# Rescheduling the next batch's projection work (turns, products and copies out of PSUM) inside the head loops of the second layer

A Trainium2 kernel in raw Bass, reviewed for correctness before it was run.

## The reference

~~~python
import numpy as np
import jax
import jax.numpy as jnp
def _softmax(x, axis=-1):
    return jax.nn.softmax(x, axis=axis)
def _gelu(x):
    return jax.nn.gelu(x, approximate=True)
def _silu(x):
    return jax.nn.silu(x)
def _sigmoid(x):
    return jax.nn.sigmoid(x)
def _layernorm(x, axis=-1, eps=1e-5):
    m = jnp.mean(x, axis=axis, keepdims=True)
    v = jnp.var(x, axis=axis, keepdims=True)
    return (x - m) / jnp.sqrt(v + eps)
def _scatter_add(tgt, idx, src, axis=0):
    return tgt.at[idx].add(src)
def _segment_sum(src, seg, n):
    return jax.ops.segment_sum(src, seg, n)
kernel_name = 'mk_adj_resnorm_d2_adj_256_4917a7'
def setup_inputs(seed: int = 0):
    np.random.seed(seed)
    _w = jnp.asarray
    def _rec_inputs():
        import jax
        import jax.numpy as jnp
        _gk = jax.random.key(seed)
        x = -0.0002928 + 1 * jax.random.normal(jax.random.fold_in(_gk, 1), (8, 2048, 256), jnp.float32)
        _a = jax.random.bernoulli(jax.random.fold_in(_gk, 2), 0.00390625, (2048, 2048))
        _a = jnp.logical_or(_a, jnp.swapaxes(_a, -1, -2))
        _a = jnp.logical_or(_a, jnp.eye(2048, dtype=bool))
        adj = _a.astype(jnp.int32)
        return x, adj
    x, adj = _rec_inputs()
    def _L0_gnn_setup():
        import jax, jax.numpy as jnp
        import numpy as np
        ALPHA = 0.2
        NEG_INF = -1000000000000.0
        key = jax.random.key(seed)
        k1, k2, k3, k4, k5 = jax.random.split(key, 5)
        B, N, C_in, C_out = (8, 2048, 256, 256)
        inp = jax.random.normal(k1, (B, N, C_in), dtype=jnp.float32)
        adj = jax.random.randint(k2, (N, N), 0, 2, dtype=jnp.int32)
        limit = 1.414 * np.sqrt(6.0 / (C_in + C_out))
        W1 = jax.random.uniform(k3, (C_in, C_out), jnp.float32, -limit, limit)
        W2 = jax.random.uniform(k4, (C_in, C_out), jnp.float32, -limit, limit)
        W3 = jax.random.uniform(k5, (C_in, C_out), jnp.float32, -limit, limit)
        return {'inp': inp, 'adj': adj, 'W1': W1, 'W2': W2, 'W3': W3}
    _L0_gnn_all = _L0_gnn_setup()
    _L0_gnn_in = {k: v for k, v in _L0_gnn_all.items() if k in ('W1', 'W2', 'W3', )}
    del _L0_gnn_all
    def _L1_gnn_setup():
        import jax, jax.numpy as jnp
        import numpy as np
        IN_DIM = 256
        OUT_DIM = 64
        NUM_HEADS = 4
        ALPHA = 0.2
        NEG_INF = -9000000000000000.0
        key = jax.random.key(seed)
        k1, k2, k3, k4 = jax.random.split(key, 4)
        B, N = (4, 2048)
        h = jax.random.normal(k1, (B, N, IN_DIM), dtype=jnp.float32)
        adj = jax.random.randint(k2, (N, N), 0, 2, dtype=jnp.int32)
        W = jax.random.normal(k3, (IN_DIM, NUM_HEADS * OUT_DIM), dtype=jnp.float32) * (1.0 / np.sqrt(IN_DIM))
        a = jax.random.normal(k4, (2 * OUT_DIM,), dtype=jnp.float32) * (1.0 / np.sqrt(2 * OUT_DIM))
        return {'h': h, 'adj': adj, 'W': W, 'a': a}
    _L1_gnn_all = _L1_gnn_setup()
    _L1_gnn_in = {k: v for k, v in _L1_gnn_all.items() if k in ('W', 'a', )}
    del _L1_gnn_all
    return {
        "x": x,
        "adj": adj,
        "L0_gnn_W1": _L0_gnn_in["W1"],
        "L0_gnn_W2": _L0_gnn_in["W2"],
        "L0_gnn_W3": _L0_gnn_in["W3"],
        "L1_gnn_W": _L1_gnn_in["W"],
        "L1_gnn_a": _L1_gnn_in["a"],
    }
def reference(x, adj, L0_gnn_W1, L0_gnn_W2, L0_gnn_W3, L1_gnn_W, L1_gnn_a):
    import jax
    import jax.numpy as jnp
    def _L0_gnn_ref(inp, adj, W1, W2, W3):
        import jax, jax.numpy as jnp
        import numpy as np
        ALPHA = 0.2
        NEG_INF = -1000000000000.0
        h1 = jnp.einsum('bnc,cd->bnd', inp, W1)
        h2 = jnp.einsum('bnc,cd->bnd', inp, W2)
        h3 = jnp.einsum('bnc,cd->bnd', inp, W3)
        e = jnp.einsum('bnd,bmd->bnm', h1, h2)
        e = jax.nn.leaky_relu(e, ALPHA)
        e = jnp.where(adj[None, :, :] > 0, e, NEG_INF)
        attention = jax.nn.softmax(e, axis=-1)
        h_prime = jnp.einsum('bnm,bmd->bnd', attention, h3)
        return jax.nn.relu(h_prime)
    def _L1_gnn_ref(h, adj, W, a):
        import jax, jax.numpy as jnp
        import numpy as np
        IN_DIM = 256
        OUT_DIM = 64
        NUM_HEADS = 4
        ALPHA = 0.2
        NEG_INF = -9000000000000000.0
        B, N, _ = h.shape
        H, D = (NUM_HEADS, OUT_DIM)
        q = (h @ W).reshape(B, N, H, D)
        a_src, a_dst = (a[:D], a[D:])
        e_src = jnp.einsum('bnhd,d->bnh', q, a_src)
        e_dst = jnp.einsum('bnhd,d->bnh', q, a_dst)
        e = e_src[:, :, None, :] + e_dst[:, None, :, :]
        e = jnp.where(e >= 0, e, ALPHA * e)
        mask = (adj > 0)[None, :, :, None]
        e = jnp.where(mask, e, NEG_INF)
        attn = jax.nn.softmax(e, axis=2)
        h_prime = jnp.einsum('bijh,bjhd->bihd', attn, q)
        return jax.nn.elu(h_prime.reshape(B, N, H * D))
    x = _layernorm(x + _L0_gnn_ref(x, adj, L0_gnn_W1, L0_gnn_W2, L0_gnn_W3), axis=-1)
    x = _layernorm(x + _L1_gnn_ref(x, adj, L1_gnn_W, L1_gnn_a), axis=-1)
    return x
_drawn_inputs = setup_inputs
def setup_inputs(seed=0):
    import zlib
    import numpy as np
    out = dict(_drawn_inputs(seed))
    spreads = {}
    factors = {}
    for name, (base, spread) in spreads.items():
        noise = np.random.default_rng([zlib.crc32(name.encode()), seed]).standard_normal(out[name].shape)
        drawn = base * np.exp(spread * noise) if base else spread * noise
        out[name] = jnp.asarray(drawn.astype(out[name].dtype))
    for name, factor in factors.items():
        out[name] = (out[name] * factor).astype(out[name].dtype)
    return out
~~~

## The kernel before

This version passed the check below.

Parts that the change does not touch are left out, as marked.

~~~python
from contextlib import ExitStack
import concourse.bass as bass
from concourse import mybir
P = 128
F32 = mybir.dt.float32
F32R = mybir.dt.float32r
F16 = mybir.dt.float16
BF16 = mybir.dt.bfloat16
U8 = mybir.dt.uint8
I32 = mybir.dt.int32
ALU = mybir.AluOpType
ACT = mybir.ActivationFunctionType
AX = mybir.AxisListType
ALPHA = 0.2
EPS = 1e-5
MASKED = -1e30
LN_1024 = 6.931471805599453
CH = 512
TB = CH // P
HUGE = 2.0 ** 100
Q_SCALE = 2048.0
DEN_SCALE = 1024.0
# ... lines 23 to 32 left out
def build_setup(nc, st, W1, W2, W3):
    ident, w3, a_hi, a_lo = st.ident, st.w3, st.a_hi, st.a_lo
    with ExitStack() as ctx:
        w1 = ctx.enter_context(nc.sbuf_tensor("w1_rows", [P, 2, 256], F32))
        w2 = ctx.enter_context(nc.sbuf_tensor("w2_rows", [P, 2, 256], F32))
        w1T = ctx.enter_context(nc.sbuf_tensor("w1T", [P, 2, 256], F32))
        w2T = ctx.enter_context(nc.sbuf_tensor("w2T", [P, 2, 256], F32))
        turned = ctx.enter_context(nc.psum_tensor("w_turned", [P, 4, CH], F32))
        a_ps = ctx.enter_context(nc.psum_tensor("a_ps", [P, 2, CH], F32))
        w_loaded = ctx.enter_context(nc.semaphore("w_loaded"))
        ident_zero = ctx.enter_context(nc.semaphore("ident_zero"))
        ident_ready = ctx.enter_context(nc.semaphore("ident_ready"))
        w_turned = ctx.enter_context(nc.semaphore("w_turned_ready"))
        wT_ready = ctx.enter_context(nc.semaphore("wT_ready"))
        a_ready = ctx.enter_context(nc.semaphore("a_ready"))
        a_hi_ready = ctx.enter_context(nc.semaphore("a_hi_ready"))
# ... lines 49 to 91 left out
def build_dense(nc, st, x, adj, x1):
    B, N, C = x.shape
    NB = N // CH
    NT = N // P
    BLOCKS = B * NB
    SLOTS = 2 * NB
    KC = C // P
    ALL = B * NT
# ... lines 100 to 102 left out
    PREP_AT = {0: (0, 1), 1: (2,), 2: (3,), 3: ()}
    Y_AT = {0: 0, 1: 1}
    Y_SPLIT_AT = 2
    TURN_AT = {NB // 2 - 1: 0, NB // 2: 1}
    with ExitStack() as ctx:
        def sb(name, shape, dt):
            return ctx.enter_context(nc.sbuf_tensor(name, shape, dt))
        def ps(name, shape, dt=F32):
            return ctx.enter_context(nc.psum_tensor(name, shape, dt))
        def sem(name):
            return ctx.enter_context(nc.semaphore(name))
# ... lines 114 to 228 left out
        def _(pe):
# ... lines 230 to 238 left out
            def make_h3(n, k):
# ... lines 240 to 243 left out
                ins.then_inc(h3_made, 1)
            def make_y(half, slot):
                passes = [(a, xt) for a, xt in ((a_hi, xT_hi), (a_hi, xT_lo), (a_lo, xT_hi))]
                for c in range(KC):
# ... lines 248 to 253 left out
                ins.then_inc(y_made, 1)
            def make_e(tile, k, base, between=None):
                base = fresh_slot(base)
                passes = ((y_hi, xT_hi), (y_hi, xT_lo), (y_lo, xT_hi))
# ... lines 258 to 310 left out
            def step(it, masks, preps, more):
# ... lines 312 to 314 left out
                for k in range(TB):
# ... lines 316 to 324 left out
                    elif more:
                        pe.wait_ge(y_lo_full, it + 2)
                        pe.wait_ge(xT_lo_full, n + (TB if preps else 0))
                        make_e(tile + TB, 0, batch_slot(it + 1), first_turns)
                    else:
# ... lines 330 to 349 left out
        def _(act):
            def copy_xT(n, k):
                act.wait_ge(xT_turned, n + 1)
                if not (isinstance(n, int) and n < 2):
                    act.wait_ge(h3_made, n - 1)
                    act.wait_ge(xT_lo_full, n - 1)
                nc.scalar.activation(xT_raw[:, k % 2, :, :].rearrange("p c n -> p (c n)"), misc_ps[:, 0:C],
                                     ACT.Copy).then_inc(xT_raw_full, 1)
            def copy_h3(n, k, slot, pv):
                act.wait_ge(h3_made, n + 1)
                if pv is not None:
                    act.wait_ge(pv_made, pv)
                nc.scalar.activation(h3_hi[:, dynamic(slot * TB + k, 1), 0:C], misc_ps[:, 0:C],
                                     ACT.Copy).then_inc(h3_hi_full, 1)
            def copy_y(half, n):
                act.wait_ge(y_made, n + 1)
                if not (isinstance(n, int) and n < 2):
                    act.wait_ge(y_lo_full, (n - half) // 2 if isinstance(n, int) else n)
                nc.scalar.activation(y_raw[:, half, :], misc_ps[:], ACT.Copy).then_inc(y_raw_full, 1)
            def split_y(blocks):
                act.wait_ge(y_raw_full, 2 * blocks + 2)
                if not (isinstance(blocks, int) and blocks == 0):
                    act.wait_ge(e_made, NB * TB * blocks)
                nc.scalar.activation(y_hi[:], y_raw[:], ACT.Copy).then_inc(y_hi_full, 1)
            def positive_part(tile, between=None):
                for bank in range(NB):
                    act.wait_ge(e_made, NB * tile + bank + 1)
# ... lines 377 to 386 left out
            def copy_pT(tile, c):
                act.wait_ge(pT_turned, NB * tile + c + 1)
                n = NB * tile + c - NB + 1
                if not (isinstance(n, int) and n <= 0):
                    act.wait_ge(pv_made, n)
                nc.scalar.activation(pT_hi[:, c, :], pT_ps[:, c % 2, :], ACT.Copy).then_inc(pT_hi_full, 1)
            def relu(tile, k):
                act.wait_ge(rden_full, tile + 1)
# ... lines 395 to 410 left out
            def step(it, masks, preps, more):
                n = preps_before(it, preps)
                tile = TB * it
                for k in range(TB):
# ... lines 415 to 439 left out
                    if more and k in Y_AT:
                        act.wait_ge(y_made, 2 * it + 3 + Y_AT[k])
                        if Y_AT[k] == 0:
                            act.wait_ge(y_lo_full, it + 1)
                        nc.scalar.activation(y_raw[:, Y_AT[k], :], misc_ps[:], ACT.Copy).then_inc(y_raw_full, 1)
                    relu(tile + k, k)
            over_blocks(act, step)
        @block.vector
        def _(dve):
            def make_mask(n):
                dve.wait_ge(adj_full, 16 * (n + 1))
                dst = notadj[:, n, :] if isinstance(n, int) else notadj[:, dynamic(n, 1), :]
                nc.vector.tensor_scalar(dst, adj_in[:], 0.0, None, ALU.is_le).then_inc(mask_made, 1)
            def split_xT(n, k, slot, scores):
                dve.wait_ge(xT_raw_full, n + 1)
                if scores is not None:
# ... lines 456 to 461 left out
                nc.vector.tensor_tensor(lo, raw, hi.bitcast(F32), ALU.subtract).then_inc(xT_lo_full, 1)
            def split_h3(n, k, slot):
                dve.wait_ge(h3_hi_full, n + 1)
                j = slot * TB + k
# ... lines 466 to 468 left out
            def split_y(blocks):
                dve.wait_ge(y_hi_full, blocks + 1)
                nc.vector.tensor_tensor(y_lo[:], y_raw[:], y_hi[:].bitcast(F32), ALU.subtract).then_inc(y_lo_full, 1)
            def mask(tile, k, row_tile, between=None):
                if not (isinstance(tile, int) and tile < 2):
                    dve.wait_ge(pT_turned, NB * tile - NB)
# ... lines 475 to 586 left out
def build_edges(nc, st, W, a):
    NT, N = st.notadj.shape[1], st.notadj.shape[2]
    C = W.shape[0]
    KC = C // P
    D = a.shape[0] // 2
    H = C // D
    ident, notadj, adjT, edgeless, w_ext = st.ident, st.notadj, st.adjT, st.edgeless, st.w_ext
    with ExitStack() as ctx:
        def sb(name, shape, dt):
            return ctx.enter_context(nc.sbuf_tensor(name, shape, dt))
        def sem(name):
            return ctx.enter_context(nc.semaphore(name))
# ... lines 599 to 607 left out
        turned = ctx.enter_context(nc.psum_tensor("edges_turned_ps", [P, NT, P], BF16))
        degree = ctx.enter_context(nc.psum_tensor("degree", [P, N], F32))
# ... lines 610 to 637 left out
        def _(pe):
            pe.wait_ge(ident16_full, 1)
            with pe.Fori(0, NT // 2) as pair:
                for k in range(2):
                    pe.wait_ge(rows_full, 2 * pair + k + 1)
                    pe.wait_ge(rows_copied, 2 * pair + k)
                    for j in range(NT):
                        ins = nc.tensor.transpose(turned[:, j, :], edge_rows[:, k, j * P:(j + 1) * P], ident16[:])
# ... lines 646 to 653 left out
        def _(act):
            with act.Fori(0, NT) as t:
                act.wait_ge(rows_turned, t + 1)
                nc.scalar.activation(adjT[:, :, dynamic(t * P, P)], turned[:], ACT.Copy).then_inc(rows_copied, 1)
        @block.vector
        def _(dve):
# ... lines 660 to 663 left out
            with dve.Fori(0, NT // 2) as pair:
                for k in range(2):
                    dve.wait_ge(rows_turned, 2 * pair)
                    nc.vector.tensor_scalar(edge_rows[:, k, :],
                                            notadj[:, dynamic(2 * pair + k, 1), :].rearrange("p o n -> p (o n)"),
# ... lines 669 to 684 left out
            dve.wait_ge(scale_full, 1)
            nc.vector.tensor_scalar(scale[:, 1:2], scale[:, 0:1], Q_SCALE, None, ALU.mult).then_inc(scaled, 1)
            dve.wait_ge(scaled, 1)
            for c in range(KC):
# ... lines 689 to 692 left out
            dve.wait_ge(degree_made, 1)
            nc.vector.tensor_scalar(edgeless[:], degree[0:1, :], 0.0, None, ALU.is_equal)
def build_heads(nc, st, x1, s_rows, out):
    B, N, C = x1.shape
    NT = N // P
    KC = C // P
    D = 64
    H = C // D
    E = D + 1
    Q = C + 2 * H
    GROUPS = CH // (2 * E)
    BANKS = -(-NT // GROUPS)
    DEPTH = 4
    RUNS = NT // DEPTH
    MID = RUNS // 2
    PAIRS = NT // 2
    PREP_HEADS = PAIRS // RUNS
    RES = 2
# ... lines 711 to 714 left out
    with ExitStack() as ctx:
        def sb(name, shape, dt):
            return ctx.enter_context(nc.sbuf_tensor(name, shape, dt))
        def sem(name):
            return ctx.enter_context(nc.semaphore(name))
        def ps(name, shape):
            return ctx.enter_context(nc.psum_tensor(name, shape, F32))
# ... lines 722 to 738 left out
        low_lo = sb("low_lo", [P, 2, NT, E], F16)
        upper = sb("upper", [P, DEPTH, N], BF16)
        lower = sb("lower", [P, 2, N], BF16)
        acc_sb = sb("acc_sb", [P, NT, 2 * E], F32)
# ... lines 743 to 753 left out
        turn_ps = ps("turn_ps", [P, CH])
        q_ps = ps("q_ps", [P, CH])
        x_in_full = [sem(f"hx_in_full{m}") for m in range(2)]
        x_turned = sem("hx_turned")
        xT_full = sem("hxT_full")
        q_made = sem("q_made")
        q_full = sem("q_full")
        s_cols_full = sem("s_cols_full")
        s_turned = sem("s_turned")
# ... lines 763 to 774 left out
        mean_full = sem("mean_full")
        values_full = sem("values_full")
        v_hi_full = sem("v_hi_full")
        v_lo_full = sem("v_lo_full")
# ... lines 779 to 806 left out
        def group(tile):
            return tile // GROUPS, tile % GROUPS * 2 * E
        def slot(b):
            return b % 2 * NT
        def of_batch(tensor, b):
            return tensor[:, dynamic(slot(b), NT), :] if not isinstance(b, int) else \
                tensor[:, slot(b):slot(b) + NT, :]
        def one(tensor, index):
            return tensor[:, dynamic(index, 1), :].rearrange("p o c -> p (o c)") if not isinstance(index, int) \
                else tensor[:, index, :]
        @block.sync
        def _(sp):
            def load_x(b, pair):
                sp.wait_ge(x_turned, PAIRS * b + pair)
                for m in range(2):
                    sp.dma_start(x_in[:, m, :], x1_rows[dynamic((NT * b + 2 * pair + m) * P, P), :]
                                 ).then_inc(x_in_full[m], 16)
            def store_s(b):
# ... lines 825 to 827 left out
            def load_s(b, h):
                sp.wait_ge(s_all_free, H * b + h + 1)
                row = s_rows[dynamic(b, 1), h * NT:(h + 1) * NT, :].rearrange("o r n -> (o r n)")
                sp.dma_start(s_all[:, h % 2, :], row.partition_broadcast(P)).then_inc(s_all_full[h % 2], 16)
            with sp.Fori(0, PAIRS) as pair:
                load_x(0, pair)
            store_s(0)
            load_s(0, 0)
            load_s(0, 1)
            def step(b, before, prep):
                for h in range(H):
                    if prep and h < PREP_HEADS:
                        with sp.Fori(h * RUNS, (h + 1) * RUNS) as pair:
                            load_x(b + 1, pair)
                    if h + 2 < H:
                        load_s(b, h + 2)
                    elif prep:
                        if h + 2 == H:
                            store_s(b + 1)
                        load_s(b + 1, h + 2 - H)
            over_batches(sp, step)
        @block.tensor
        def _(pe):
            def turn(b, pair):
                for m in range(2):
                    pe.wait_ge(x_in_full[m], 16 * (PAIRS * b + pair) + 16)
                pe.wait_ge(xT_full, PAIRS * b + pair)
                if not (isinstance(b, int) and b == 0):
                    pe.wait_ge(s_turned_full, b)
                for m in range(2):
                    for c in range(KC):
                        ins = nc.tensor.transpose(turn_ps[:, (m * KC + c) * P:(m * KC + c + 1) * P],
                                                  x_in[:, m, c * P:(c + 1) * P], ident[:])
                ins.then_inc(x_turned, 1)
            def make_q(b, pair, m):
                pe.wait_ge(xT_full, PAIRS * b + pair + 1)
                pe.wait_ge(q_full, NT * b + 2 * pair + m)
                if not (isinstance(b, int) and b == 0):
                    pe.wait_ge(mean_full, b)
                for c in range(KC):
                    ins = nc.tensor.matmul(q_ps[:, 0:Q], xT[:, m, c, :], w_ext[:, c, :],
                                           start=(c == 0), stop=(c == KC - 1))
                ins.then_inc(q_made, 1)
            def s_and_mean(b):
                pe.wait_ge(s_cols_full, b + 1)
                pe.wait_ge(xT_full, PAIRS * b + PAIRS)
                pe.wait_ge(q_full, NT * b + NT)
                for t in range(NT):
                    ins = nc.tensor.matmul(q_ps[0:1, 0:C], st.mean_ones[:, 0:1], one(q, slot(b) + t)[:, 0:C],
                                           start=(t == 0), stop=(t == NT - 1))
                    if t == 0:
                        nc.tensor.transpose(turn_ps[0:H * NT, 0:P], s_cols[:].rearrange("p h t -> p (h t)"),
                                            ident[:]).then_inc(s_turned, 1)
                ins.then_inc(mean_made, 1)
            def products(b, h, run, prep):
                for k in range(DEPTH):
                    j = DEPTH * run + k
                    jn = (H * b + h) * NT + j
                    pe.wait_ge(lower_full, jn + 1)
                    for tile in range(NT):
                        bank, at = group(tile)
                        for edges, col, parts in ((upper[:, k, :], at, (up_hi, up_lo)),
                                                  (lower[:, k % 2, :], at + E, (low_hi, low_lo))):
                            for v in parts:
                                ins = nc.tensor.matmul(
                                    acc[:, bank, col:col + E], edges[:, tile * P:(tile + 1) * P],
                                    one(v[:, h % 2, :, :], j), start=False, stop=True, skip_group_check=True)
                    ins.then_inc(edges_free, 1)
                    if prep and h < PREP_HEADS:
                        if k == 0:
                            turn(b + 1, RUNS * h + run)
                        elif k < 3:
                            make_q(b + 1, RUNS * h + run, k - 1)
            pe.sem_inc(acc_read, BANKS)
            pe.sem_inc(edges_free, DEPTH)
            with pe.Fori(0, PAIRS) as pair:
                turn(0, pair)
                make_q(0, pair, 0)
                make_q(0, pair, 1)
            s_and_mean(0)
            def step(b, before, prep):
                pe.wait_ge(mean_full, b + 1)
                for h in range(H):
                    n = H * b + h
                    pe.wait_ge(v_lo_full, 2 * n + 2)
                    for tile in range(NT):
                        bank, at = group(tile)
                        if at == 0:
                            pe.wait_ge(acc_read, BANKS * n + bank + 1)
                        for m, mean in enumerate((mean_hi, mean_lo)):
                            nc.tensor.matmul(acc[:, bank, at:at + E], edgeless[0:1, tile * P:(tile + 1) * P],
                                             mean[0:1, h, :], start=(at == 0 and m == 0), stop=True,
                                             skip_group_check=True)
                    with pe.Fori(0, MID) as run:
                        products(b, h, run, prep)
                    if prep and h == H - 2:
                        s_and_mean(b + 1)
                    with pe.Fori(MID, RUNS) as run:
                        products(b, h, run, prep)
                    pe.wait_ge(edges_free, DEPTH + n * NT + NT)
                    pe.nop().then_inc(acc_made, 1)
            over_batches(pe, step)
        @block.scalar
        def _(act):
            def copy_q(b, pair):
                act.wait_ge(x_turned, PAIRS * b + pair + 1)
                act.wait_ge(q_made, NT * b + 2 * pair)
                nc.scalar.activation(xT[:].rearrange("p m c n -> p (m c n)"), turn_ps[:, 0:2 * C],
                                     ACT.Copy).then_inc(xT_full, 1)
                for m in range(2):
                    act.wait_ge(x_turned, 1)
                    act.wait_ge(q_made, NT * b + 2 * pair + m + 1)
                    if not (isinstance(b, int) and b == 0):
                        act.wait_ge(values_full, 2 * H * (b - 1))
                    nc.scalar.activation(one(q, slot(b) + 2 * pair + m), q_ps[:, 0:Q], ACT.Copy).then_inc(q_full, 1)
            def copy_s(b):
                act.wait_ge(s_turned, b + 1)
                act.wait_ge(s_stored, 16 * b)
                nc.scalar.activation(s_turned_sb[:], turn_ps[0:H * NT, 0:P], ACT.Copy).then_inc(s_turned_full, 1)
            def factors(b):
                for tensor, source, scale in ((up_factor, d_less, 1.0), (low_factor, d_less, ALPHA),
                                              (row_factor, s_more, ALPHA - 1)):
                    act.wait_ge(d_huge_full, 1)
                    act.wait_ge(differences_full, 2 * b + 2)
                    if not (isinstance(b, int) and b == 0):
                        act.wait_ge(weighted_full, H * (b - 1))
                    nc.scalar.activation(of_batch(tensor, b), source[:], ACT.Exp, scale=scale).then_inc(factors_full, 1)
                act.wait_ge(mean_made, b + 1)
                if not (isinstance(b, int) and b == 0):
                    act.wait_ge(edges_free, (H * b - 1) * NT + DEPTH + 1)
                nc.scalar.activation(mean_hi[0:1, :, 0:D], q_ps[0:1, 0:C].rearrange("p (h d) -> p h d", h=H),
                                     ACT.Copy).then_inc(mean_hi_full, 1)
            def steps(b, h, run, tiles=range(DEPTH)):
                for k in tiles:
                    j = DEPTH * run + k
                    jn = (H * b + h) * NT + j
                    act.wait_ge(d_huge_full, 1)
                    act.wait_ge(edges_free, jn + 1)
                    nc.scalar.activation(upper[:, k, :], s_all[:, h % 2, :], ACT.Relu,
                                         bias=one(d_huge, slot(b) + j)[:, h:h + 1],
                                         scale=HUGE).then_inc(step_full, 1)
            def split_values(n, h, used):
                for m, hi in enumerate((up_hi, low_hi)):
                    act.wait_ge(values_full, 2 * n + m + 1)
                    if used is not None:
                        act.wait_ge(acc_made, used)
                    nc.scalar.activation(hi[:, h % 2, :, :], values[:, m, :, :], ACT.Copy).then_inc(v_hi_full, 1)
            def copy_acc(n):
                act.wait_ge(acc_made, n + 1)
                act.wait_ge(elu_full, n)
                for bank in range(BANKS):
                    tiles = min(GROUPS, NT - GROUPS * bank)
                    nc.scalar.activation(acc_sb[:, GROUPS * bank:GROUPS * bank + tiles, :].rearrange("p t e -> p (t e)"),
                                         acc[:, bank, 0:tiles * 2 * E], ACT.Copy).then_inc(acc_read, 1)
            def elu_exp(n):
                act.wait_ge(negative_full, n + 1)
                nc.scalar.activation(negative, negative, ACT.Exp).then_inc(exp_full, 1)
            act.sem_inc(s_all_free, 2)
            with act.Fori(0, PAIRS) as pair:
                copy_q(0, pair)
            copy_s(0)
            factors(0)
            split_values(0, 0, None)
            def step(b, before, prep):
                act.wait_ge(d_huge_full, b + 1)
                for h in range(H):
                    n = H * b + h
                    follows = before or h > 0
                    preparing = prep and h < PREP_HEADS
                    act.wait_ge(s_all_full[h % 2], 16 * (H // 2 * b + h // 2) + 16)
                    steps(b, h, 0, range(DEPTH - 1))
                    if follows:
                        copy_acc(n - 1)
                    steps(b, h, 0, (DEPTH - 1,))
                    if preparing:
                        copy_q(b + 1, RUNS * h)
                    if MID > 1:
                        with act.Fori(1, MID) as run:
                            steps(b, h, run)
                            if preparing:
                                copy_q(b + 1, RUNS * h + run)
                    if h + 1 < H:
                        split_values(n + 1, h + 1, H * b + h if h > 0 or before else None)
                    if prep and h == H - 1:
                        factors(b + 1)
                    if MID < RUNS - 1:
                        with act.Fori(MID, RUNS - 1) as run:
                            steps(b, h, run)
                            if preparing:
                                copy_q(b + 1, RUNS * h + run)
                    if follows:
                        elu_exp(n - 1)
                    steps(b, h, RUNS - 1)
                    if preparing:
                        copy_q(b + 1, RUNS * h + RUNS - 1)
                    if prep and h == H - 2:
                        copy_s(b + 1)
                    if prep and h == H - 1:
                        split_values(H * b + H, 0, H * b + H - 1)
                    act.wait_ge(step_full, n * NT + NT)
                    act.sem_inc(s_all_free, 1)
            over_batches(act, step)
            copy_acc(H * B - 1)
            elu_exp(H * B - 1)
        @block.gpsimd
        def _(pool):
            def top_of_d(b):
                pool.wait_ge(d_max_part, b + 1)
                nc.gpsimd.tensor_tensor(pause[:, 0:1], st.minus_half[:], st.minus_half[:], ALU.add)
                nc.gpsimd.partition_all_reduce(d_max[:, 1, :], d_max[:, 0, :], P,
                                               bass.bass_isa.ReduceOp.max).then_inc(d_max_full, 1)
            def make_values(b, h):
                for m, factor in enumerate((up_factor, low_factor)):
                    pool.wait_ge(factors_full, 1)
                    pool.wait_ge(factors_full, 3 * b + 2)
                    pool.wait_ge(v_lo_full, 2 * (H * b + h))
                    own = of_batch(factor, b)[:, :, h:h + 1]
                    nc.gpsimd.tensor_tensor(values[:, m, :, 0:D], of_batch(q, b)[:, :, h * D:(h + 1) * D],
                                            own.to_broadcast([P, NT, D]), ALU.mult)
                    nc.gpsimd.tensor_tensor(values[:, m, :, D:E], own,
                                            st.den_scale[:, 0:1].unsqueeze(1).to_broadcast([P, NT, 1]),
                                            ALU.mult).then_inc(values_full, 1)
            def split_values(b, h):
                for m, (hi, lo) in enumerate(((up_hi, up_lo), (low_hi, low_lo))):
                    pool.wait_ge(v_hi_full, 2 * (H * b + h) + m + 1)
                    nc.gpsimd.tensor_tensor(lo[:, h % 2, :, :], values[:, m, :, :], hi[:, h % 2, :, :],
                                            ALU.subtract).then_inc(v_lo_full, 1)
            def add_parts(b, h):
                n = H * b + h
                pool.wait_ge(factors_full, 1)
                pool.wait_ge(acc_read, BANKS * (n + 2))
                nc.gpsimd.tensor_tensor(acc_sb[:, :, E:2 * E], acc_sb[:, :, E:2 * E],
                                        of_batch(row_factor, b)[:, :, h:h + 1].to_broadcast([P, NT, E]),
                                        ALU.mult).then_inc(acc_scaled, 1)
# ... lines 1062 to 1064 left out
            def load_residual(b, pairs):
                for two in pairs:
                    pool.wait_ge(summed_full, PAIRS * b + max(two - RES + 1, 0))
                    rows = x1_rows[dynamic((NT * b + 2 * two) * P, 2 * P), :].rearrange("(t p) c -> p t c", p=P)
                    pool.dma_start(x_res[:, two % RES, :, :], rows).then_inc(x_res_full[two % RES], 16)
# ... lines 1070 to 1080 left out
            split_values(0, 0)
            def step(b, before, prep):
                for h in range(H):
                    if before and h == 0:
# ... lines 1085 to 1087 left out
                    if h > 0:
                        add_parts(b, h - 1)
                    elif before:
                        add_parts(b - 1, H - 1)
                    if h + 1 < H:
                        split_values(b, h + 1)
                    if before and h == 0:
                        load_residual(b - 1, range(RES, PAIRS))
                        invert_deviation(b - 1)
                    if before and h == 1:
                        store(b - 1)
                    if prep and h == H - 2:
                        top_of_d(b + 1)
                    if prep and h == H - 1:
                        make_values(b + 1, 0)
                        split_values(b + 1, 0)
            over_batches(pool, step)
            load_residual(B - 1, range(RES))
            add_parts(B - 1, H - 1)
            load_residual(B - 1, range(RES, PAIRS))
            invert_deviation(B - 1)
            store(B - 1)
            pool.wait_ge(out_stored, 32 * B)
        @block.vector
        def _(dve):
            def s_and_top(b):
                d = of_batch(q, b)[:, :, C + H:Q]
                dve.wait_ge(q_full, 1)
                dve.wait_ge(q_full, NT * b + NT)
                dve.wait_ge(s_turned, b)
                nc.vector.tensor_copy(s_cols[:], of_batch(q, b)[:, :, C:C + H].rearrange("p t h -> p h t")).then_inc(s_cols_full, 1)
                nc.vector.tensor_reduce(d_max[:, 0, :], d.rearrange("p t h -> p h t"), AX.X,
                                        ALU.max).then_inc(d_max_part, 1)
                if not (isinstance(b, int) and b == 0):
                    dve.wait_ge(q_full, 1)
                    dve.wait_ge(step_full, H * NT * (b - 1))
                nc.vector.tensor_scalar(of_batch(d_huge, b), d, HUGE, None, ALU.mult).then_inc(d_huge_full, 1)
            def differences(b):
                dve.wait_ge(q_full, 1)
                dve.wait_ge(d_max_full, b + 1)
                dve.wait_ge(factors_full, 3 * b)
# ... lines 1129 to 1131 left out
                dve.wait_ge(s_sum_full, b + 1)
                nc.vector.tensor_scalar(s_more[:], s_more[:], 0.0, None, ALU.max).then_inc(differences_full, 1)
            def split_mean(b):
                dve.wait_ge(mean_hi_full, b + 1)
                nc.vector.tensor_tensor(mean_lo[0:1, :, 0:D], q_ps[0:1, 0:C].rearrange("p (h d) -> p h d", h=H),
                                        mean_hi[0:1, :, 0:D], ALU.subtract).then_inc(mean_full, 1)
            def edges(b, h, run):
                for two in range(0, DEPTH, 2):
                    tiles = []
                    for k in (two, two + 1):
                        j = DEPTH * run + k
                        jn = (H * b + h) * NT + j
                        adjacent = one(adjT, j)
                        tiles.append((k, jn, adjacent))
                        dve.wait_ge(step_full, jn + 1)
                        nc.vector.tensor_tensor(upper[:, k, :], upper[:, k, :], adjacent,
                                                ALU.min).then_inc(upper_full, 1)
                    for k, jn, adjacent in tiles:
                        dve.wait_ge(upper_full, jn + 1)
                        dve.wait_ge(edges_free, jn + (DEPTH - 1))
                        nc.vector.tensor_tensor(lower[:, k % 2, :], adjacent, upper[:, k, :],
                                                ALU.subtract).then_inc(lower_full, 1)
            def mix(b, h):
# ... lines 1155 to 1157 left out
                dve.wait_ge(rden_full, 2 * n + 1)
                nc.vector.tensor_scalar(rden[:, 1, :], rden[:, 0, :], st.unscale[:, 0:1], None, ALU.mult).then_inc(rden_full, 1)
                dve.wait_ge(rden_full, 2 * n + 2)
                dve.wait_ge(out_stored, 32 * b)
# ... lines 1162 to 1164 left out
                dve.wait_ge(mixed_full, n + 1)
                nc.vector.tensor_scalar(negative, h_out[:, :, h * D:(h + 1) * D], 0.0, None,
                                        ALU.min).then_inc(negative_full, 1)
            def elu(b, h):
# ... lines 1169 to 1173 left out
            def residual(b):
                dve.wait_ge(elu_full, H * b + H)
                for two in range(PAIRS):
                    dve.wait_ge(x_res_full[two % RES], 16 * (PAIRS // RES * b + two // RES) + 16)
                    pair_out = h_out[:, 2 * two:2 * two + 2, :].rearrange("p t c -> p (t c)")
                    nc.vector.scalar_tensor_tensor(out=pair_out, in0=pair_out, scalar=-1.0,
                                                   in1=x_res[:, two % RES, :, :].rearrange("p t c -> p (t c)"),
                                                   op0=ALU.add, op1=ALU.add).then_inc(summed_full, 1)
                dve.wait_ge(summed_full, PAIRS * (b + 1))
                for t in range(NT):
                    nc.vector.bn_stats(stats[:, t, :], h_out[:, t, :]).then_inc(stats_full, 1)
# ... lines 1185 to 1188 left out
                dve.wait_ge(meanvar_full, NT * (b + 1))
                nc.vector.tensor_scalar(vareps[:], meanvar[:, :, 1:2].rearrange("p t o -> p (t o)"), EPS, None,
                                        ALU.add).then_inc(vareps_full, 1)
            def normalise(b):
# ... lines 1193 to 1200 left out
            split_mean(0)
            def step(b, before, prep):
                for h in range(H):
                    edges(b, h, 0)
                    if before and h == 1:
                        normalise(b - 1)
                    if prep and h == H - 2:
                        s_and_top(b + 1)
                    if MID > 1:
                        with dve.Fori(1, MID) as run:
                            edges(b, h, run)
                    if h > 0:
# ... lines 1213 to 1234 left out
def bass_two_graph_layers(nc, x, adj, W1, W2, W3, W, a, out):
    B, N, C = x.shape
    x1 = nc.dram_tensor("x1", x.shape, F32, kind="Internal").ap()
    s_rows = nc.dram_tensor("s_rows", (B, N // P * (C // (a.shape[0] // 2)), P), F32, kind="Internal").ap()
    st = Store()
    with ExitStack() as ctx:
        def sb(name, shape, dt):
            return ctx.enter_context(nc.sbuf_tensor(name, shape, dt))
# ... lines 1243 to 1245 left out
        st.notadj = mask.enter_context(nc.sbuf_tensor("notadj", [P, N // P, N], U8, side="right"))
        with ExitStack() as dense:
            def sd(name, shape, dt):
                return dense.enter_context(nc.sbuf_tensor(name, shape, dt))
# ... lines 1250 to 1255 left out
        NT = N // P
        H = C // (a.shape[0] // 2)
        E = C // H + 1
# ... lines 1259 to 1269 left out
_INS = ["x", "adj", "L0_gnn_W1", "L0_gnn_W2", "L0_gnn_W3", "L1_gnn_W", "L1_gnn_a"]
def kernel(**inputs):
# ... lines 1272 to 1277 left out
    for name in _INS:
        a = _np.ascontiguousarray(inputs[name])
        arrays[f"in_{name}_dram"] = a
        args.append(nc.dram_tensor(f"in_{name}_dram", a.shape, _mybir.dt.from_np(a.dtype), kind="ExternalInput").ap())
    shape = inputs["x"].shape
    args.append(nc.dram_tensor("out_0_dram", shape, _mybir.dt.float32, kind="ExternalOutput").ap())
# ... lines 1284 to 1287 left out
~~~

## The change

While the heads of batch b run, the tensor engine also turns x1 for batch b+1 and multiplies it by `w_ext`, and the scalar engine carries both results out of PSUM. The change spreads this work more evenly. The tensor engine turns a pair at the start of a run and makes its two products after the second and fourth edge tiles. The scalar engine copies a pair's turned rows at the end of that run and its two q tiles between the steps of the next run, so neither engine should have to stand and wait for the other.

~~~diff
--- before.py
+++ after.py
@@ -879,8 +879,11 @@
                         nc.tensor.transpose(turn_ps[0:H * NT, 0:P], s_cols[:].rearrange("p h t -> p (h t)"),
                                             ident[:]).then_inc(s_turned, 1)
                 ins.then_inc(mean_made, 1)
             def products(b, h, run, prep):
+                preparing = prep and h < PREP_HEADS
+                if preparing:
+                    turn(b + 1, RUNS * h + run)
                 for k in range(DEPTH):
                     j = DEPTH * run + k
                     jn = (H * b + h) * NT + j
                     pe.wait_ge(lower_full, jn + 1)
@@ -892,13 +895,10 @@
                                 ins = nc.tensor.matmul(
                                     acc[:, bank, col:col + E], edges[:, tile * P:(tile + 1) * P],
                                     one(v[:, h % 2, :, :], j), start=False, stop=True, skip_group_check=True)
                     ins.then_inc(edges_free, 1)
-                    if prep and h < PREP_HEADS:
-                        if k == 0:
-                            turn(b + 1, RUNS * h + run)
-                        elif k < 3:
-                            make_q(b + 1, RUNS * h + run, k - 1)
+                    if preparing and k % 2 == 1:
+                        make_q(b + 1, RUNS * h + run, k // 2)
             pe.sem_inc(acc_read, BANKS)
             pe.sem_inc(edges_free, DEPTH)
             with pe.Fori(0, PAIRS) as pair:
                 turn(0, pair)
@@ -928,19 +928,19 @@
                     pe.nop().then_inc(acc_made, 1)
             over_batches(pe, step)
         @block.scalar
         def _(act):
-            def copy_q(b, pair):
+            def copy_xT(b, pair):
                 act.wait_ge(x_turned, PAIRS * b + pair + 1)
                 act.wait_ge(q_made, NT * b + 2 * pair)
                 nc.scalar.activation(xT[:].rearrange("p m c n -> p (m c n)"), turn_ps[:, 0:2 * C],
                                      ACT.Copy).then_inc(xT_full, 1)
-                for m in range(2):
-                    act.wait_ge(x_turned, 1)
-                    act.wait_ge(q_made, NT * b + 2 * pair + m + 1)
-                    if not (isinstance(b, int) and b == 0):
-                        act.wait_ge(values_full, 2 * H * (b - 1))
-                    nc.scalar.activation(one(q, slot(b) + 2 * pair + m), q_ps[:, 0:Q], ACT.Copy).then_inc(q_full, 1)
+            def copy_q(b, pair, m):
+                act.wait_ge(x_turned, 1)
+                act.wait_ge(q_made, NT * b + 2 * pair + m + 1)
+                if not (isinstance(b, int) and b == 0):
+                    act.wait_ge(values_full, 2 * H * (b - 1))
+                nc.scalar.activation(one(q, slot(b) + 2 * pair + m), q_ps[:, 0:Q], ACT.Copy).then_inc(q_full, 1)
             def copy_s(b):
                 act.wait_ge(s_turned, b + 1)
                 act.wait_ge(s_stored, 16 * b)
                 nc.scalar.activation(s_turned_sb[:], turn_ps[0:H * NT, 0:P], ACT.Copy).then_inc(s_turned_full, 1)
@@ -965,8 +965,22 @@
                     act.wait_ge(edges_free, jn + 1)
                     nc.scalar.activation(upper[:, k, :], s_all[:, h % 2, :], ACT.Relu,
                                          bias=one(d_huge, slot(b) + j)[:, h:h + 1],
                                          scale=HUGE).then_inc(step_full, 1)
+            def steps_and_q(b, h, run, prep, inside=None):
+                pair = RUNS * h + run
+                copies = prep and not (isinstance(pair, int) and not 0 < pair <= PAIRS) and h <= PREP_HEADS
+                steps(b, h, run, (0, 1))
+                if copies:
+                    copy_q(b + 1, pair - 1, 0)
+                steps(b, h, run, (2,))
+                if inside:
+                    inside()
+                steps(b, h, run, (3,))
+                if copies:
+                    copy_q(b + 1, pair - 1, 1)
+                if prep and h < PREP_HEADS:
+                    copy_xT(b + 1, pair)
             def split_values(n, h, used):
                 for m, hi in enumerate((up_hi, low_hi)):
                     act.wait_ge(values_full, 2 * n + m + 1)
                     if used is not None:
@@ -983,44 +997,35 @@
                 act.wait_ge(negative_full, n + 1)
                 nc.scalar.activation(negative, negative, ACT.Exp).then_inc(exp_full, 1)
             act.sem_inc(s_all_free, 2)
             with act.Fori(0, PAIRS) as pair:
-                copy_q(0, pair)
+                copy_xT(0, pair)
+                copy_q(0, pair, 0)
+                copy_q(0, pair, 1)
             copy_s(0)
             factors(0)
             split_values(0, 0, None)
             def step(b, before, prep):
                 act.wait_ge(d_huge_full, b + 1)
                 for h in range(H):
                     n = H * b + h
                     follows = before or h > 0
-                    preparing = prep and h < PREP_HEADS
                     act.wait_ge(s_all_full[h % 2], 16 * (H // 2 * b + h // 2) + 16)
-                    steps(b, h, 0, range(DEPTH - 1))
-                    if follows:
-                        copy_acc(n - 1)
-                    steps(b, h, 0, (DEPTH - 1,))
-                    if preparing:
-                        copy_q(b + 1, RUNS * h)
+                    steps_and_q(b, h, 0, prep, (lambda m=n - 1: copy_acc(m)) if follows else None)
+                    still = prep and h < PREP_HEADS
                     if MID > 1:
                         with act.Fori(1, MID) as run:
-                            steps(b, h, run)
-                            if preparing:
-                                copy_q(b + 1, RUNS * h + run)
+                            steps_and_q(b, h, run, still)
                     if h + 1 < H:
                         split_values(n + 1, h + 1, H * b + h if h > 0 or before else None)
                     if prep and h == H - 1:
                         factors(b + 1)
                     if MID < RUNS - 1:
                         with act.Fori(MID, RUNS - 1) as run:
-                            steps(b, h, run)
-                            if preparing:
-                                copy_q(b + 1, RUNS * h + run)
+                            steps_and_q(b, h, run, still)
                     if follows:
                         elu_exp(n - 1)
-                    steps(b, h, RUNS - 1)
-                    if preparing:
-                        copy_q(b + 1, RUNS * h + RUNS - 1)
+                    steps_and_q(b, h, RUNS - 1, still)
                     if prep and h == H - 2:
                         copy_s(b + 1)
                     if prep and h == H - 1:
                         split_values(H * b + H, 0, H * b + H - 1)
~~~

## The check

The check is the build for the chip, then a run in the instruction-level simulator with its race detector on. The run must end, and the outputs must be finite and agree with the reference within bounds. The ways it can end:

A. it passes
B. a data race: two accesses to the same memory (SBUF, PSUM or DRAM) that nothing orders, a PSUM bank conflict among them
C. a semaphore race: a wait that different increments can meet, or an increment or clear that is not ordered with a wait and can change what the wait sees
D. deadlock or hang: instructions wait on each other for ever, whether the build finds the cycle, the simulator stops, or the run times out
E. NaN or inf turns up in an output or on the way
F. wrong values: finite, but they differ from the reference by more than the check allows
G. a read of memory that was never written or still holds another tile's data, or an access out of bounds
H. the build refuses the kernel: no space, an operand or instruction that the hardware rules do not allow, or a check of the builder such as low-precision accumulation
I. the chip stops the program with an error

## The review, before the run

Sizes: NT=16, H=4, RUNS=4, MID=2, PAIRS=8, PREP_HEADS=2, DEPTH=4. `acc` takes 6 banks, and `turn_ps` and `q_ps` take one each.

**Coverage of the delayed copies.** `copy_q(b + 1, pair - 1, m)` runs one run after `copy_xT(b + 1, pair - 1)`.
- Head 0, run 0 gives the integer pair 0, and `not 0 < pair <= PAIRS` suppresses the copy.
- Head 0 runs 1..3 copy pairs 0..2, and head 1 runs 0..3 copy pairs 3..6.
- Head 2, run 0 gives pair 8 and copies pair 7. It passes `h <= PREP_HEADS`, and it receives `prep`, not `still`.
- The rest of head 2 gets `still=False`. Head 3, run 0 gives 12 and is rejected. The last batch has prep false.

That makes eight `copy_xT` and sixteen `copy_q` per batch, as before. The smallest loop value is run=1, so `pair - 1` never goes negative. `k // 2` for k=1,3 gives m=0,1.

**`turn_ps`.** `turn(pair)` waits `xT_full >= PAIRS*b + pair`, so the previous copy has finished. `copy_xT` waits `x_turned`. `s_and_mean` waits for all of `xT_full`, and the next batch's turns wait on `s_turned_full`.

**`q_ps`.** `make_q` waits `q_full >= NT*b + 2*pair + m`, which means every earlier q copy. It also waits `mean_full` against the readers of the mean. No bank is read by ACT while PE writes it.

**`xT`.** `copy_xT` still waits `q_made >= NT*b + 2*pair`, so both products of the previous pair have read it.

**`q`.** The slot alternates by batch, and the `values_full` wait is kept. DVE's `s_and_top` and PE's `s_and_mean` wait for the full `q_full` count. `factors(b+1)`, which releases the pool's reads of q, comes on ACT in head 3, after the last copy in head 2.

**`x_in`.** The load waits on `x_turned` and the turn waits on both `x_in_full` semaphores. Moving the turn earlier only makes PE wait sooner.

**Deadlock, the place that deserves the least trust.** `make_q(pair, 1)` ends PE's run r and now waits for `copy_q(pair, 0)`, which ACT issues in run r+1 after steps 0 and 1.
- Those steps wait `edges_free >= jn + 1`. With the initial DEPTH they need only products k=0,1 of run r, which PE issued before that wait.
- `copy_q(pair, 0)` needs `make_q(pair, 0)`, placed after k=1 of run r. That needs `copy_xT(pair)` at the end of ACT's run r, which needs `turn(pair)` at the start of PE's run r and products of run r-1 only.
- Step 3 of run r needs product k=3 of run r-1, not of run r. DVE can therefore make all of run r's edges.

At the middle of a head, ACT passes `split_values(n + 1, ...)` between the two runs. PE now depends on it slightly earlier, but its next product already depended on it through `step_full`. The `acc_made` wait there concerns head n-1, which is finished. `make_values` does not wait for PE's later runs.

At the head boundary, `acc_made` follows `make_q(4h+3, 1)`, which waits for ACT's steps 0,1 of head h+1. `copy_acc` comes after step 2, so the q copy is not behind it. `s_all_full` for h+1 was requested once head h-1 ended. On sync, head 1's `load_x` stands behind `load_s(b, 2)`, which needs ACT to end head 0. That needs nothing PE issues in head 1.

In head 2, DVE's `s_and_top` waits for pair 7's second copy after step 3 of run 0. Its product belongs to PE's head 1. `s_and_mean` then runs between PE's run groups, so there is no cycle.

**Smaller matters.** The prologue keeps its order. `copy_acc` stays between steps 2 and 3, and the lambda binds `n - 1`. No semaphore gains a second incrementing engine. Shapes, dtypes and matmul start flags are unchanged, so values should be too. Dynamic subtraction is already used elsewhere (`values_full, 2 * H * (b - 1)`), and the number of register-held operands per loop is about the same.

Chances: A 90%, B 3%, C 1%, D 3%, E 0.5%, F 1%, G 0.5%, H 0.7%, I 0.3%.

Forecast: A.

## The result

The version passed the check.

## Which parts matter

Each of these was run through the same check:

- the change without its part at lines 896 to 900 (from `if prep and h < PREP_HEADS:`) of the kernel before: failed with a data race ("RaceCondition: Single-core race (core 0) / READ(hx_in) without proper synchronization with prior op WRITE(hx_in) that updates hx_in_full0 to 160, but this READ only waited on hx_in_full0 >= 144. The prior op is SDMA packets on HWDGE queue of SP (qSPDynamicHW) engines 0,1,2,3,4,5,6,7,8,9,10,11,12,13,14,15 (#426 on engine 0). / Prior Instruction I-7924 :  SP DMACopy out=[dt.float32@hx_in_set:[[512, 128], [1, 256]], R64[SP_bcreg0_lo:SP_bcreg0_hi]] in=[dt.float32@x1_set:R[SP_tmp_7922][[256, 128], [1, 256]], R64[SP_bcreg0_lo:SP_bcreg0_hi]] queue=qSPDynamicHW ")

## Why

NT=16, H=4, RUNS=4, PAIRS=8, PREP_HEADS=2 and DEPTH=4 throughout.

**`x_in`, and each turn exactly once.** The load of a pair waits `sp.wait_ge(x_turned, PAIRS * b + pair)`, so one increment of `x_turned` frees the buffer. This is sound only if each pair is turned once. The change adds a turn at the head of `products` and removes the one under `k == 0`.

The run that kept the old block shows what happens otherwise. The prologue leaves `x_turned` at 8, and the first turn of batch 1, pair 0 makes it 9. The load of batch 1, pair 1 waits for at least 9, so it goes ahead. The old block then turns pair 0 again, waiting only for 16·8+16 = 144, while that load brings `hx_in_full0` to 16·9+16 = 160. These are the two numbers in the tool's message.

**`q_ps` and `xT`.** `make_q` waits `pe.wait_ge(q_full, NT * b + 2 * pair + m)`, which counts every earlier q tile copied out of `q_ps`; the readers of the mean there are covered by its wait on `mean_full`. `copy_q` waits `q_made` at `NT * b + 2 * pair + m + 1`. `copy_xT` waits `q_made` at `NT * b + 2 * pair`, so both products of the previous pair have read `xT`. These counts depend on the order of the copies among themselves, which splitting `copy_q` kept, and not on where between the steps they stand.

**Every q tile copied once.** The copies trail by one run:
- Head 0, run 0 has the integer pair 0 and is refused by `not 0 < pair <= PAIRS`.
- Head 0, runs 1 to 3 copy pairs 0 to 2. Head 1 copies pairs 3 to 6.
- Head 2, run 0 has pair 8 and copies pair 7. It passes `h <= PREP_HEADS`, and run 0 gets `prep`, not `still`.
- Head 3, run 0 has pair 12 and is refused.

With `still` on run 0, pair 7 would never be copied. `make_q` for pair 7, m=1 would then wait for `q_full` for ever, with `s_and_mean` behind it (not run).

**No cycle inside a run.** On the tensor engine, run r is: turn, products k=0 and 1, `make_q` m=0, products k=2 and 3, `make_q` m=1. On the scalar engine, run r is: steps 0 and 1, q copy m=0 of the previous pair, step 2, step 3, q copy m=1, `copy_xT`.
- `make_q` m=0 waits for `copy_xT` at the end of the scalar engine's run r. Step 3 before it waits `edges_free >= 4r+4`. Less the initial 4, that is 4r products, the last being k=3 of run r-1.
- `make_q` m=1 waits for the q copy m=0 in the scalar engine's run r+1. Step 1 there needs 4r+2 products, that is k=0 and k=1 of run r, which stand before that `make_q`.

**The head boundary.** The tensor engine issues `make_q` for the last pair, m=1, then the `acc_made` increment. The scalar engine runs the q copy m=0, step 2, then `copy_acc` through `inside`. `copy_acc` waits for `acc_made`, which stands behind a `make_q` that waits for the q copy, and the q copy is already done. Had `inside()` come before the first `copy_q`, each side would have held what the other waited for (not run).

**Sync queue.** The loads for head 1 stand behind `load_s(b, 2)`, which waits for the scalar engine to end head 0. Nothing in that head waits for the tensor engine's head 1, so the earlier turn closes no cycle there.

**Not settled.** One part was left out in a run, and it decides only the pairing of the two tensor-engine edits. The scalar-engine edits were not tried apart, so the deadlock argument rests on reading and on the pass. No run shown gives a time, so the gain in speed is open.

## On a chip

The pass gives no time on a chip, so whether the new order saves waiting there rests on nothing shown. For the bank hand-overs, the Trainium skill's "PSUM — Partial Sum Buffer" says that two engines in one bank and quadrant at once raise an error, and that an increment attached to the producing engine instruction fires on its completion. The code attaches the increments for `q_ps` and `turn_ps` in that way.

## The review in hindsight

The forecast was right. Two steps decided it: counting the delayed copies to pair 7 in head 2, run 0, and placing the q copy before `copy_acc` at the head boundary.

Two steps were thinner than they read. On `x_in` it says "Moving the turn earlier only makes PE wait sooner", without stating that the load's count holds only with one turn per pair. The run with the old block kept shows that this is what the removal protects.

It also says "DVE can therefore make all of run r's edges" from the `upper` side alone. The `lower` side waits `dve.wait_ge(edges_free, jn + (DEPTH - 1))`, so tiles 2 and 3 need products k=0 and k=1 of the same run. Both stand before `make_q` m=0, so the conclusion survives.

## What to carry to other kernels

When an operation that increments a semaphore is moved, check that the old copy is gone: a second issue can release a later counted wait one trip early, and it can read a buffer that the first issue already gave up for refilling. When copies are delayed by one trip, count the first and last trips with real numbers, and find which later trip carries the last copy. After such a move, write out both engines' code order at each boundary and check that what a wait needs stands ahead of anything blocked by it.
